# A change to a kernel

A Trainium2 kernel in raw Bass. Each change is traced through the code before it is run; then its result is given, and at the end why.

## The inputs

The reference program's inputs, by name, type and shape:

~~~text
x: float32 [512, 512]
src: int32 [16896]
dst: int32 [16896]
edge_type_2: int32 [16896]
L0_gnn_Wq: float32 [512, 512]
L0_gnn_bq: float32 [512]
L0_gnn_Wk: float32 [512, 512]
L0_gnn_bk: float32 [512]
L0_gnn_Wv: float32 [512, 512]
L0_gnn_bv: float32 [512]
L0_gnn_Wo: float32 [512, 512]
L0_gnn_bo: float32 [512]
L0_gnn_W1: float32 [512, 1024]
L0_gnn_b1: float32 [1024]
L0_gnn_W2: float32 [1024, 512]
L0_gnn_b2: float32 [512]
L0_gnn_g1: float32 [512]
L0_gnn_be1: float32 [512]
L0_gnn_g2: float32 [512]
L0_gnn_be2: float32 [512]
L1_gnn_lin_W: float32 [512, 512]
L1_gnn_lin_b: float32 [512]
L1_gnn_lin_a: float32 [512]
L1_gnn_conv_W1: float32 [2, 512, 512]
L1_gnn_conv_b1: float32 [2, 512]
L1_gnn_conv_a: float32 [2]
L1_gnn_conv_W2: float32 [2, 512, 512]
L1_gnn_conv_b2: float32 [2, 512]
L1_gnn_bn_gamma: float32 [2, 512]
L1_gnn_bn_beta: float32 [2, 512]
L2_gnn_W: float32 [512, 512]
L2_gnn_b: float32 [512]
L3_gnn_basis1: float32 [30, 512, 512]
L3_gnn_att1: float32 [2, 30]
L3_gnn_gate_w1: float32 [2, 512, 1]
L3_gnn_root1: float32 [512, 512]
L3_gnn_bias1: float32 [512]
L3_gnn_basis2: float32 [30, 512, 512]
L3_gnn_att2: float32 [2, 30]
L3_gnn_gate_w2: float32 [2, 512, 1]
L3_gnn_root2: float32 [512, 512]
L3_gnn_bias2: float32 [512]
~~~

## The kernel

This version passes the check below. Parts that the changes do not touch are left out, as marked.

~~~python
from contextlib import ExitStack
import concourse.bass as bass
import numpy as np
from concourse import mybir
F32 = mybir.dt.float32
F32R = mybir.dt.float32r
BF16 = mybir.dt.bfloat16
F16 = mybir.dt.float16
I32 = mybir.dt.int32
ALU = mybir.AluOpType
ACT = mybir.ActivationFunctionType
P = 128
N = 512
D = 512
C = D // P
HEADS = 8
HD = D // HEADS
EDGES = 16896
ECH = EDGES // P
LN_EPS = 1e-5
FIELDS = 2 * C
FBITS = 3
UNIT_BITS = FBITS * (FIELDS - 1)
TOO_MANY = 1.0e6
HOT = 16
NORM_AT, TURN_AT, FIRST_TILE, TILE_EVERY = 4, 12, 20, 9
TILE_LAG = 8
def act_hots(n):
    return n // 5 * 3 + (0, 0, 1, 1, 2)[n % 5]
def on_act(n):
    return act_hots(n + 1) > act_hots(n)
assert EDGES % P == 0 and FBITS * FIELDS <= 24
BASES = 30
RELS = 2
KB = C * BASES
Q = RELS * C
COLT = 4
UNITS = P // COLT
BATCH = 4
BATCHES = UNITS // BATCH
WEIGHTS = ("q", "k", "v", "o", "f1a", "f1b", "f2a", "f2b", "lin",
           "c1_0", "c2_0", "c1_1", "c2_1", "gcn", "root1", "root2")
WSLOTS = 4
LAST_READ = {"q": ("q_psum", C), "k": ("k_psum", C), "v": ("v_psum", C), "o": ("o_psum", C),
# ... lines 45 to 47 left out
ROWS = ("bv", "bo", "g1", "be1", "b2", "g2", "be2", "lin_b", "lin_a", "gcn_b", "bias1", "bias2")
RSLOTS = 6
COLS = {}
# ... lines 51 to 53 left out
NCOLS = sum(n for _, n in COLS.values())
def build(nc, x, src, dst, etype, weights, rows, cols, alphas, att, basis, scratch, out):
    with ExitStack() as ctx:
        def sb(name, shape, dt=F32):
            return ctx.enter_context(nc.sbuf_tensor(name, shape, dt))
        names = {}
        def sem(name):
            if name not in names:
                names[name] = ctx.enter_context(nc.semaphore(name))
            return names[name]
        bank = [ctx.enter_context(nc.psum_tensor(f"bank{i}", [P, N], F32)) for i in range(8)]
        def places(first, then):
            with ExitStack() as early:
                a = [early.enter_context(nc.sbuf_tensor(*t)) for t in first]
            return a + [ctx.enter_context(nc.sbuf_tensor(*t)) for t in then]
        xr = sb("xr", [P, C, D])
        hr = sb("hr", [P, C, D])
        hT = sb("hT", [P, C, D])
# ... lines 72 to 74 left out
        vr, adjT, G0_hi, G0_lo = places(
            [("vr", [P, C, D], F32), ("adjT", [P, C, N], F32)],
            [("G0_hi", [P, C, D], F32R), ("G0_lo", [P, C, D], F32R)])
        s01, gated0_hi, gated0_lo = places(
            [("s01", [P, 2 * C, D], F32)],
            [("gated0_hi", [P, C, D], F32R), ("gated0_lo", [P, C, D], F32R)])
# ... lines 81 to 89 left out
        softmax_tmp, mask, edge_i, dst_part, edge_f, edge_w, _, gated1_hi, gated1_lo = places(
            [("softmax_tmp", [P, C, N // 2], F32), ("mask", [P, C, N], BF16), ("edge_i", [P, 3, ECH], I32),
             ("dst_part", [P, 2, ECH], I32), ("edge_f", [P, 5, ECH], F32), ("edge_w", [P, ECH], I32),
             ("unused", [P, 2 * C * D - C * N // 2 - C * N // 2 - 11 * ECH], F32)],
            [("gated1_hi", [P, C, D], F32R), ("gated1_lo", [P, C, D], F32R)])
# ... lines 95 to 106 left out
        ones = sb("ones", [P, 1])
# ... lines 108 to 113 left out
        packed = adjT[:, 3, :].bitcast(I32)
        digits = s01[:, :, :].bitcast(I32)
        def col(name, i=0, n=1):
            at = COLS[name][0]
            return colsb[:, at + i:at + i + n]
        def row(name):
            return rring[:, ROWS.index(name) % RSLOTS, :]
        def weight(name):
            slot = WEIGHTS.index(name) % WSLOTS
            return (wring01 if slot < 2 else wring23)[:, slot % 2, :, :]
        def need_row(eng, name):
            i = ROWS.index(name)
            eng.wait_ge(sem(f"row_slot{i % RSLOTS}_loaded"), 16 * (i // RSLOTS + 1))
        def need_weight(eng, name):
            i = WEIGHTS.index(name)
            eng.wait_ge(sem(f"weight_slot{i % WSLOTS}_loaded"), 16 * (i // WSLOTS + 1))
        def st(use, c, a, b=None):
            return stat[:, use, c, a:(a + 1 if b is None else b)]
        def norms(use, c):
            return 2 * C + 2 * c + use - 1 if use in (2, 3) else use * C + c + 1
        def blk(t, c):
            return slice(c * t, (c + 1) * t)
        with nc.Block() as block:
# ... lines 137 to 140 left out
                sp.dma_start(xr[:, :, :], x).then_inc(sem("x_loaded"), 16)
# ... lines 142 to 159 left out
                        sp.wait_ge(sem("stage_ready"), (b + 1) * BATCH)
# ... lines 161 to 175 left out
                pool.memset(ones[:, :], 1.0).then_inc(sem("ones"), 1)
# ... lines 177 to 221 left out
            def _(act):
                def root(use, c):
                    act.wait_ge(sem("var_inverse"), norms(use, c))
                    act.activation(st(use, c, 9), st(use, c, 8), ACT.Sqrt).then_inc(sem("rstd"), 1)
                def relu_norm(use, c, done):
                    root(use, c)
                    act.wait_ge(sem(f"nbias{use}"), c + 1)
                    act.activation(hr[:, c, :], xr[:, c, :], ACT.Relu, scale=st(use, c, 9),
                                   bias=st(use, c, 10)).then_inc(sem(done), 1)
                def turn(done, dest, c):
                    act.wait_ge(sem(done + "_psum"), c + 1)
                    act.copy(dest[:, :, blk(P, c)],
                             bank[4 + c % 2][:, :].rearrange("p (f n) -> p f n", f=C)).then_inc(sem(done), 1)
                def take(done, dest, c, bias=0.0, func=ACT.Identity, b=None):
                    act.wait_ge(sem(done + "_psum"), c + 1)
                    act.activation(dest, bank[c % C][:, :], func, bias=bias).then_inc(sem(b or done), 1)
                def stage_units(first, n):
                    for u in range(first, first + n):
                        b = u // BATCH
                        act.wait_ge(sem("basis_used"), u + 1)
                        if b >= 2 and u % BATCH == 0:
                            act.wait_ge(sem(f"w_stored{b % 2}"), (b // 2) * COLT * 16)
                        act.copy(stage[:, b % 2, u % BATCH, :], bank[6 + u % 2][:, :]).then_inc(
                            sem("stage_ready"), 1)
                def qk_take(t):
                    which, c = divmod(t, C)
                    if which == 0:
                        act.wait_ge(sem("bq8"), 1)
                        act.wait_ge(sem("q_psum"), c + 1)
                        act.activation(qT[:, c, :], bank[c][:, :], ACT.Identity, scale=HD ** -0.5,
                                       bias=bq8[:, c:c + 1]).then_inc(sem("q"), 1)
                    else:
                        take("k", kT[:, c, :], c, col("bk", c))
                def distances(i):
                    n = my_chunks[i]
                    if i >= 2:
                        act.wait_ge(sem("act_hot_ready"), i - 1)
                    act.activation(distance[:, i % 2, :], iota[:, 0:P], ACT.Abs, scale=-1.0,
                                   bias=dst_lo[:, n:n + 1]).then_inc(sem("distance"), 1)
                my_chunks = [n for n in range(ECH) if on_act(n)]
                act.wait_ge(sem("edge_step"), 8)
                act.wait_ge(sem("iota"), 1)
                distances(0)
                for n in range(ECH):
                    if on_act(n):
                        i = act_hots(n)
                        if i + 1 < len(my_chunks):
# ... lines 269 to 271 left out
                            act.wait_ge(sem("hot_used"), n - HOT + 1)
                        act.activation(hot_d[:, n % HOT, :], distance[:, i % 2, :], ACT.Relu,
                                       scale=minus_w[:, n:n + 1], bias=weight_f[:, n:n + 1]).then_inc(
                                           sem("act_hot_ready"), 1)
                    if n == NORM_AT:
                        for c in range(C):
                            relu_norm(0, c, "h0")
                    if TURN_AT + 4 <= n < TURN_AT + 8:
                        turn("hT0", hT, n - TURN_AT - 4)
                    t, at = divmod(n - FIRST_TILE - TILE_LAG, TILE_EVERY)
                    if at == 0 and 0 <= t < 2 * C:
                        if t == 0:
                            act.wait_ge(sem("cols_loaded"), 32)
                        qk_take(t)
                act.wait_ge(sem("digits"), C)
                act.activation(cnt[:, 0, :, :], digits[:, 0:C, :], ACT.Copy,
                               accum_out=tally[:, 0:1]).then_inc(sem("counts0"), 1)
                for it in range(2 * C):
                    act.wait_ge(sem("centred"), it + 1)
                    sc = s01[:, (it % 2) * C:(it % 2 + 1) * C, :]
                    act.activation(sc, sc, ACT.Exp).then_inc(sem("exped"), 1)
                    stage_units(it * BATCH, BATCH)
                act.wait_ge(sem("pv_used"), 2 * C)
                for c in range(C):
                    act.copy(s0[:, c, :], bank[c][:, :]).then_inc(sem("ao"), 1)
                root(1, 0)
                root(1, 1)
                stage_units(32, 2)
                root(1, 2)
                root(1, 3)
                stage_units(34, 2)
                for c in range(C):
                    turn("h1T", hT, c)
                for t in range(2 * C):
                    take("ff1", s01[:, t, :], t, col("b1", t), ACT.Relu)
                stage_units(36, 2)
                for c in range(C):
                    root(2, c)
                    relu_norm(3, c, "h2")
                    if c == 1:
                        turn("hT2", hT, 0)
                        turn("hT2", hT, 1)
                stage_units(38, 2)
                turn("hT2", hT, 2)
                turn("hT2", hT, 3)
                def batch_norm(l, c):
                    root(4 + l, c)
                    act.wait_ge(sem(f"bnb{l}"), c + 1)
                    act.activation(s1[:, c, :], s1[:, c, :], ACT.Relu, scale=st(4 + l, c, 10),
                                   bias=st(4 + l, c, 11)).then_inc(sem(f"bn{l}"), 1)
                for c in range(C):
                    take("agg0", hT[:, c, :], c)
                for l in range(2):
# ... lines 325 to 330 left out
                    take(f"c2_{l}", s1[:, 2, :], 2, col("c2b", l * C + 2))
                    take(f"c2_{l}", s1[:, 3, :], 3, col("c2b", l * C + 3))
                    if l == 0:
                        stage_units(40, 2)
                        batch_norm(0, 2)
                        turn("x3", vr, 0)
                        batch_norm(0, 3)
# ... lines 338 to 341 left out
                        turn("x3", vr, 3)
                        take("agg1", hT[:, 2, :], 2)
                        take("agg1", hT[:, 3, :], 3)
                        stage_units(42, 2)
                    else:
                        stage_units(44, 1)
                        batch_norm(1, 2)
                        stage_units(45, 1)
                        batch_norm(1, 3)
                        stage_units(46, 4)
                act.wait_ge(sem("deg"), 1)
                act.activation(gcn_s[:, :, 2], gcn_s[:, :, 1], ACT.Sqrt).then_inc(sem("dinv"), 1)
                for c in range(C):
                    root(6, c)
                    act.wait_ge(sem("gcn_nb"), c + 1)
                    act.activation(hr[:, c, :], xr[:, c, :], ACT.Relu, scale=gcn_s[:, c, 3:4],
                                   bias=gcn_s[:, c, 4:5]).then_inc(sem("h_gcn"), 1)
                    if c == 1:
                        stage_units(50, 2)
                for c in range(C):
                    take("agg2", hT[:, c, :], c)
                stage_units(52, 2)
                def gates(layer, c):
                    act.wait_ge(sem("gates_psum"), layer * C + c + 1)
                    act.activation(gate[:, layer, c, :], bank[4 + c % 2][:, 0:RELS], ACT.Sigmoid).then_inc(
                        sem("sigmoid"), 1)
                def gated(layer, c):
                    act.wait_ge(sem("sigmoid"), layer * C + c + 1)
                    for rel, g in enumerate((gated0_hi, gated1_hi)):
                        act.activation(g[:, c, :], hr[:, c, :], ACT.Copy,
                                       scale=gate[:, layer, c, rel:rel + 1]).then_inc(sem("gated_hi"), 1)
                def G_hi(layer, rel):
                    for c in range(C):
                        act.wait_ge(sem(f"G{rel}_psum"), layer * C + c + 1)
                        act.copy((G0_hi, G1_hi)[rel][:, c, :], bank[c][:, :]).then_inc(sem("G_hi"), 1)
# ... lines 377 to 382 left out
                    act.copy(w_hi[:, blk(C, rel), :], qkw[:, blk(C, rel), :]).then_inc(sem("w_hi"), 1)
                relu_norm(7, 0, "h_rel0")
                relu_norm(7, 1, "h_rel0")
                stage_units(54, 2)
                turn("relT0", hT, 0)
                turn("relT0", hT, 1)
                stage_units(56, 2)
                relu_norm(7, 2, "h_rel0")
                stage_units(58, 2)
                relu_norm(7, 3, "h_rel0")
                gates(0, 0)
                gates(0, 1)
                gated(0, 0)
                gated(0, 1)
                stage_units(60, 2)
                turn("relT0", hT, 2)
                turn("relT0", hT, 3)
                stage_units(62, 2)
                gates(0, 2)
                gates(0, 3)
                gated(0, 2)
# ... lines 404 to 419 left out
            def _(dve):
                steps = [0]
                def step(ins):
                    steps[0] += 1
                    ins.then_inc(sem("dve_step"), 1)
                    return steps[0]
                def after(n):
                    dve.wait_ge(sem("dve_step"), n)
# ... lines 428 to 444 left out
                def one_hots(n):
                    if n >= HOT:
                        dve.wait_ge(sem("hot_used"), n - HOT + 1)
                    if not on_act(n):
                        dve.tensor_scalar(hot_d[:, n % HOT, :], iota[:, 0:P], dst_lo[:, n:n + 1],
                                          weight_f[:, n:n + 1], ALU.is_equal, ALU.mult).then_inc(
                                              sem("hot_ready"), 1)
                    dve.tensor_scalar(hot_s[:, n % HOT, :], iota[:, :], src_f[:, n:n + 1], None,
                                      ALU.is_equal).then_inc(sem("hot_ready"), 1)
                def norm_stats(use, t, c, width=1):
                    dve.bn_stats(st(use, c, 0, 6), t).then_inc(sem("dve_step"), 1)
                    steps[0] += 1
                    after(steps[0])
                    after(step(dve.bn_aggr(st(use, c, 6, 8), st(use, c, 0, 6))))
                    after(step(dve.tensor_scalar(st(use, c, 7), st(use, c, 7), LN_EPS, None, ALU.add)))
                    dve.reciprocal(st(use, c, 8), st(use, c, 7)).then_inc(sem("var_inverse"), 1)
                def nbias(use, c):
                    dve.wait_ge(sem("rstd"), norms(use, c))
                    dve.tensor_scalar(st(use, c, 10), st(use, c, 6), st(use, c, 9), -1.0, ALU.mult,
                                      ALU.mult).then_inc(sem(f"nbias{use}"), 1)
                def relu_norm_stats(use, ready):
                    for c in range(C):
                        if ready:
                            dve.wait_ge(sem(ready), c + 1)
                        norm_stats(use, xr[:, c, :], c)
                        nbias(use, c)
                dve.wait_ge(sem("cols_loaded"), 32)
                dve.tensor_scalar(bq8[:, :], col("bq", 0, C), HD ** -0.5, None, ALU.mult).then_inc(sem("bq8"), 1)
                for n in range(ECH):
                    one_hots(n)
                    if n == NORM_AT:
                        dve.wait_ge(sem("x_loaded"), 16)
                        relu_norm_stats(0, None)
                dve.wait_ge(sem("hot_used"), ECH)
                dve.tensor_scalar(packed, bank[7][:, :], 2.0 ** UNIT_BITS, None, ALU.mult).then_inc(
                    sem("packed"), 1)
                dve.reduce_max(tally[:, 2:3], bank[7][:, :], axis=mybir.AxisListType.X).then_inc(sem("packed"), 1)
                dve.wait_ge(sem("packed"), 2)
# ... lines 483 to 492 left out
                dve.wait_ge(sem("tally_step"), 1)
                dve.scalar_tensor_tensor(tally[:, 3:4], tally[:, 3:4], tally[:, 0:1], tally[:, 1:2], ALU.add,
                                         ALU.add).then_inc(sem("tally"), 1)
                need_row(dve, "bv")
                for c in range(C):
                    dve.wait_ge(sem("v_psum"), c + 1)
                    dve.tensor_tensor(vr[:, c, :], bank[c][:, :], row("bv"), ALU.add).then_inc(sem("v"), 1)
                dve.wait_ge(sem("tally_sum"), 1)
                dve.tensor_scalar(flag[:, :], bank[6][0:1, 0:1], float(EDGES), None, ALU.is_equal).then_inc(
                    sem("flag"), 1)
# ... lines 503 to 525 left out
                        sem("mask"), 1)
                NH = N // 2
                tmp = softmax_tmp
                def scores_of(it):
                    return s01[:, (it % 2) * C:(it % 2 + 1) * C, :].rearrange("p c (a n) -> p (c a) n", a=2)
                def take_scores(it):
                    half_n, m = divmod(it, C)
                    if it >= 2:
                        dve.wait_ge(sem("pv_used"), it - 1)
                    dve.wait_ge(sem("mask"), m + 1)
                    for q in range(4):
                        h0 = 4 * (q // 2) + q % 2
                        dve.wait_ge(sem("scores_psum"), it * 4 + q + 1)
                        dve.tensor_tensor(scores_of(it)[:, h0:h0 + 3:2, :],
                                          bank[4 + q % 2][:, :].rearrange("p (a n) -> p a n", a=2),
                                          mask[:, m, blk(NH, half_n)].unsqueeze(1).to_broadcast([P, 2, NH]),
                                          ALU.mult).then_inc(sem("scores"), 1)
                take_scores(0)
                need_row(dve, "bo")
                for it in range(2 * C):
                    sc = scores_of(it)
# ... lines 547 to 549 left out
                    after(step(dve.tensor_tensor(tmp[:, 0:4, :], sc[:, 0:4, :], sc[:, 4:8, :], ALU.max)))
                    after(step(dve.tensor_tensor(tmp[:, 0:2, :], tmp[:, 0:2, :], tmp[:, 2:4, :], ALU.max)))
                    after(step(dve.tensor_tensor(tmp[:, 0, :], tmp[:, 0, :], tmp[:, 1, :], ALU.max)))
                    dve.tensor_tensor(sc, sc, tmp[:, 0:1, :].to_broadcast([P, HEADS, NH]),
                                      ALU.subtract).then_inc(sem("centred"), 1)
                    if it + 1 < 2 * C:
                        take_scores(it + 1)
                    else:
                        for c in range(C):
                            dve.wait_ge(sem("hT0_psum"), c + 1)
                            dve.tensor_tensor(hr[:, c, :], hr[:, c, :], row("bo"), ALU.add).then_inc(
                                sem("h_plus_bo"), 1)
                    dve.wait_ge(sem("exped"), it + 1)
                    after(step(dve.tensor_tensor(tmp[:, 0:4, :], sc[:, 0:4, :], sc[:, 4:8, :], ALU.add)))
                    after(step(dve.tensor_tensor(tmp[:, 0:2, :], tmp[:, 0:2, :], tmp[:, 2:4, :], ALU.add)))
                    after(step(dve.tensor_tensor(tmp[:, 0, :], tmp[:, 0, :], tmp[:, 1, :], ALU.add)))
                    after(step(dve.reciprocal(tmp[:, 1, :], tmp[:, 0, :])))
                    dve.tensor_tensor(sc, sc, tmp[:, 1:2, :].to_broadcast([P, HEADS, NH]),
                                      ALU.mult).then_inc(sem("probs"), 1)
                def affine_norm(use, t, c, g, be, dest, done):
                    dve.wait_ge(sem("var_inverse"), norms(use, c))
                    after(step(dve.scalar_tensor_tensor(t, t, st(use, c, 6), row(g), ALU.subtract, ALU.mult)))
                    dve.wait_ge(sem("rstd"), norms(use, c))
                    dve.scalar_tensor_tensor(dest, t, st(use, c, 9), be, ALU.mult, ALU.add).then_inc(sem(done), 1)
# ... lines 574 to 596 left out
                    dve.wait_ge(sem("h0"), c + 1)
# ... lines 598 to 652 left out
                    dve.wait_ge(sem("gcn_psum"), c + 1)
# ... lines 654 to 681 left out
                dve.wait_ge(sem("gcn_psum"), C)
# ... lines 683 to 715 left out
            def _(pe):
                def turn(src, c, ready, done, free=None):
                    pe.wait_ge(sem(ready), c + 1)
                    if c >= 2:
                        pe.wait_ge(sem(done), c - 1)
                    elif free:
                        pe.wait_ge(sem(free), C)
                    for f in range(C):
                        mm = pe.transpose(bank[4 + c % 2][:, blk(P, f)], src[:, c, blk(P, f)], ident[:, :])
                    mm.then_inc(sem(done + "_psum"), 1)
                def units(first, n):
                    for u in range(first, first + n):
                        if u == 0:
                            pe.wait_ge(sem("att_loaded"), 16 * 2 * Q)
                        if u >= 2:
                            pe.wait_ge(sem("stage_ready"), u - 1)
                        pe.wait_ge(sem(f"basis{u % BATCH}_loaded"), 16 * (u // BATCH + 1))
                        for j in range(COLT):
                            mm = pe.matmul(bank[6 + u % 2][32 * j:32 * j + 32, :], attw[0:KB, u // UNITS, :],
                                           bring[0:KB, u % BATCH, j, :], start=True, stop=True,
                                           tile_position=(0, 32 * j))
                        mm.then_inc(sem("basis_used"), 1)
                IN_PAIRS = [(c, k) for pair in ((0, 1), (2, 3)) for k in range(C) for c in pair]
                BY_TILE = [(c, k) for c in range(C) for k in range(C)]
                ALL_BANKS = [(c, k) for k in range(C) for c in range(C)]
# ... lines 741 to 752 left out
                def stage_T(wname, rhs, ready, done, **kw):
                    need_weight(pe, wname)
                    w = weight(wname)
                    products(lambda k, c: w[:, k, blk(P, c)], lambda k, c: rhs[:, k, :], ready, done, **kw)
                def stage_row(wname, lhs, ready, done, **kw):
                    need_weight(pe, wname)
                    w = weight(wname)
                    products(lambda k, c: lhs[:, k, blk(P, c)], lambda k, c: w[:, k, :], ready, done, **kw)
                def aggregate(lhs, over, ready, done, **kw):
                    products(lambda k, c: lhs[:, k, blk(P, c)], lambda k, c: over[:, k, :], ready, done, **kw)
                def count(n):
                    pe.wait_ge(sem("hot_ready"), 2 * (n + 1) - act_hots(n + 1))
                    if on_act(n):
                        pe.wait_ge(sem("act_hot_ready"), act_hots(n + 1))
                    pe.matmul(bank[7][:, :], hot_d[:, n % HOT, :], hot_s[:, n % HOT, :], start=(n == 0),
                              stop=(n == ECH - 1)).then_inc(sem("hot_used"), 1)
                def qkv_tile(t):
                    which, c = divmod(t, C)
                    w = weight("qkv"[which])
                    if c == 0:
                        need_weight(pe, "qkv"[which])
                    if which:
                        pe.wait_ge(sem("qkv"[which - 1]), c + 1)
                    for k in range(C):
                        a, b = ((w[:, k, blk(P, c)], hT[:, k, :]) if which < 2 else
                                (hT[:, k, blk(P, c)], w[:, k, :]))
                        mm = pe.matmul(bank[c][:, :], a, b, start=(k == 0), stop=(k == C - 1))
                    mm.then_inc(sem("qkv"[which] + "_psum"), 1)
                first, every = FIRST_TILE, TILE_EVERY
                pe.wait_ge(sem("ident"), 1)
                for n in range(ECH):
                    count(n)
                    if TURN_AT <= n < TURN_AT + C:
                        turn(hr, n - TURN_AT, "h0", "hT0")
                    if n == first:
                        pe.wait_ge(sem("hT0"), C)
                    if n >= first and (n - first) % every == 0 and (n - first) // every < 3 * C:
                        qkv_tile((n - first) // every)
                for t in range((ECH - 1 - first) // every + 1, 3 * C):
                    qkv_tile(t)
                pe.wait_ge(sem("tally"), 1)
                pe.wait_ge(sem("ones"), 1)
                pe.matmul(bank[6][0:1, 0:1], tally[:, 3:4], ones[:, :], start=True, stop=True).then_inc(
                    sem("tally_sum"), 1)
                pe.wait_ge(sem("flag"), 1)
# ... lines 798 to 814 left out
                        for c in range(C):
                            mm = pe.matmul(bank[c][:, :], zeros[:, 0:P], zeros[:, :], start=False, stop=True)
                        mm.then_inc(sem("slow_counted"), 1)
                pe.wait_ge(sem("v"), C)
                NH = N // 2
                pe.wait_ge(sem("k"), C)
                pe.wait_ge(sem("cols_loaded"), 32)
                def scores(it):
                    half_n, m = divmod(it, C)
                    for q in range(4):
                        h0 = 4 * (q // 2) + q % 2
                        at = HD * (q % 2)
                        if it or q >= 2:
                            pe.wait_ge(sem("scores"), it * 4 + q - 1)
                        for a in range(2):
                            t = (h0 + 2 * a) // 2
                            mm = pe.matmul(bank[4 + q % 2][:, blk(NH, a)], kT[at:at + HD, t, blk(P, m)],
                                           qT[at:at + HD, t, blk(NH, half_n)], start=True, stop=True)
                        mm.then_inc(sem("scores_psum"), 1)
                scores(0)
                for it in range(2 * C):
                    if it + 1 < 2 * C:
                        scores(it + 1)
                    units(it * BATCH, BATCH)
                    half_n, m = divmod(it, C)
                    sc = s01[:, (it % 2) * C:(it % 2 + 1) * C, :].rearrange("p c (a n) -> p (c a) n", a=2)
                    pe.wait_ge(sem("probs"), it + 1)
# ... lines 842 to 844 left out
                                       sc[:, h, :], start=(m == 0), stop=(m == C - 1), skip_group_check=True)
                    mm.then_inc(sem("pv_used"), 1)
                stage_row("o", s0, "ao", "o_psum")
                units(32, 4)
                for c in range(C):
                    turn(vr, c, "h1", "h1T", "scores")
                pe.wait_ge(sem("h1T"), C)
# ... lines 852 to 858 left out
                for cs in ((0, 1), (2, 3)):
# ... lines 860 to 864 left out
                                           start=(k == 0), stop=(k == 2 * C - 1))
                            if k == 2 * C - 1:
                                mm.then_inc(sem("ff2_psum"), 1)
                    if cs == (0, 1):
                        units(36, 2)
                turn(hr, 0, "h2", "hT2", "adjT")
                turn(hr, 1, "h2", "hT2", "adjT")
                need_weight(pe, "lin")
                def lin_tile(c):
                    pe.wait_ge(sem("hT2"), c + 1)
                    pe.wait_ge(sem("x1"), c + 1)
                    for k in range(C):
                        mm = pe.matmul(bank[c][:, :], hT[:, k, blk(P, c)], weight("lin")[:, k, :],
                                       start=(k == 0), stop=(k == C - 1))
                    mm.then_inc(sem("lin_psum"), 1)
                lin_tile(0)
                lin_tile(1)
                units(38, 2)
                turn(hr, 2, "h2", "hT2")
                lin_tile(2)
                turn(hr, 3, "h2", "hT2")
                lin_tile(3)
                pe.wait_ge(sem("adjT"), C)
                aggregate(vr, adjT, "x2", "agg0_psum")
                stage_T("c1_0", hT, "agg0", "c1_0_psum")
                stage_T("c2_0", s0, "c1_0", "c2_0_psum")
                units(40, 2)
                for c in range(C):
                    turn(s1, c, "bn0", "x3", "hT2")
                    if c:
                        pe.wait_ge(sem("x3"), c)
                        aggregate(vr, adjT, None, "agg1_psum", order=BY_TILE, cs=(c - 1,))
                pe.wait_ge(sem("x3"), C)
                aggregate(vr, adjT, None, "agg1_psum", order=BY_TILE, cs=(C - 1,))
                units(42, 2)
                stage_T("c1_1", hT, "agg1", "c1_1_psum")
                stage_T("c2_1", s0, "c1_1", "c2_1_psum")
                units(44, 4)
                pe.wait_ge(sem("bn1"), C)
                pe.wait_ge(sem("x3"), C)
                for c in range(C):
# ... lines 906 to 908 left out
                        mm = pe.transpose(bank[4 + c % 2][:, blk(P, f)], s1[:, f, blk(P, c)], ident[:, :])
                    mm.then_inc(sem("x4_psum"), 1)
                    if c == 1:
                        units(48, 2)
                units(50, 2)
                aggregate(hr, adjT, "h_gcn", "agg2_psum")
                units(52, 2)
                stage_row("gcn", hT, "agg2", "gcn_psum", cs=(0, 1))
                units(54, 2)
                stage_row("gcn", hT, "agg2", "gcn_psum", cs=(2, 3))
                def gates(layer, c):
                    pe.wait_ge(sem(f"relT{layer}"), c + 1)
                    for k in range(C):
                        mm = pe.matmul(bank[4 + c % 2][:, 0:RELS], hT[:, k, blk(P, c)],
                                       col(f"gw{layer + 1}", k * RELS, RELS), start=(k == 0), stop=(k == C - 1))
                    mm.then_inc(sem("gates_psum"), 1)
                def G(layer, rel, ks):
                    parts = ((gated0_hi, gated0_lo), (gated1_hi, gated1_lo))[rel]
                    def rounds(dt, counts):
                        for k in ks:
                            pe.wait_ge(sem(f"gated{rel}"), layer * C + k + 1)
                            for f in range(C):
                                if k == 0 and (rel or layer):
                                    pe.wait_ge(sem("G0" if rel else "rel0_out"), (layer * C if rel else 0) + f + 1)
                                for i, g in enumerate(parts):
                                    mm = pe.matmul(bank[f][:, :], g[:, k, blk(P, f)].bitcast(dt),
                                                   counts[:, rel, k, :], start=(k == 0 and i == 0),
                                                   stop=(k == C - 1 and i == 1))
                                if k == C - 1:
                                    mm.then_inc(sem(f"G{rel}_psum"), 1)
                    with pe.If(fits < 1):
                        rounds(F32, cnt)
                    with pe.Else():
                        pe.wait_ge(sem("cnt_r"), RELS)
                        rounds(F32R, cnt_r)
# ... lines 944 to 957 left out
                def turn_rel(layer, ready, c, free):
                    if c >= 2:
                        pe.wait_ge(sem("sigmoid"), layer * C + c - 1)
                    turn(hr, c, ready, f"relT{layer}", free)
                turn_rel(0, "h_rel0", 0, "x5")
                turn_rel(0, "h_rel0", 1, "x5")
                units(56, 4)
                gates(0, 0)
                gates(0, 1)
                units(60, 2)
                turn_rel(0, "h_rel0", 2, None)
                turn_rel(0, "h_rel0", 3, None)
                units(62, 2)
                gates(0, 2)
                gates(0, 3)
                G(0, 0, range(C))
# ... lines 974 to 990 left out
def _chunked(w):
    return np.ascontiguousarray(w.reshape(C, P, -1).transpose(1, 0, 2))
def kernel(**inputs):
# ... lines 994 to 1020 left out
    args = [nc.dram_tensor(f"in_{k}", a.shape, mybir.dt.from_np(a.dtype), kind="ExternalInput").ap()
            for k, a in arrays.items()]
    scratch = nc.dram_tensor("w_scratch", (2, P, Q, D), F32, kind="Internal").ap()
    out = nc.dram_tensor("out_0", (P, C, D), F32, kind="ExternalOutput").ap()
# ... lines 1025 to 1028 left out
~~~

## The check

Each version is built for the chip and then run in the instruction-level simulator with its race detector on. The run must end, and the outputs must be finite and agree with the reference within bounds. A version can fail by a data race, a semaphore race, a deadlock, NaN or inf, wrong values, a read of memory that it has not written, or a refusal by the build. The simulator fills memory that was never written with NaN and refuses most reads of bytes that still belong to an earlier tile.

## Change 1, to the kernel above

~~~diff
--- before.py
+++ after.py
@@ -23,7 +23,7 @@
 UNIT_BITS = FBITS * (FIELDS - 1)
 TOO_MANY = 1.0e6
 HOT = 16
-NORM_AT, TURN_AT, FIRST_TILE, TILE_EVERY = 4, 12, 20, 9
+FIRST_TILE, TILE_EVERY = 2, 10
 TILE_LAG = 8
 def act_hots(n):
     return n // 5 * 3 + (0, 0, 1, 1, 2)[n % 5]
@@ -38,6 +38,7 @@
 UNITS = P // COLT
 BATCH = 4
 BATCHES = UNITS // BATCH
+EARLY_UNITS = 8
 WEIGHTS = ("q", "k", "v", "o", "f1a", "f1b", "f2a", "f2b", "lin",
            "c1_0", "c2_0", "c1_1", "c2_1", "gcn", "root1", "root2")
 WSLOTS = 4
@@ -235,8 +236,9 @@
                 def take(done, dest, c, bias=0.0, func=ACT.Identity, b=None):
                     act.wait_ge(sem(done + "_psum"), c + 1)
                     act.activation(dest, bank[c % C][:, :], func, bias=bias).then_inc(sem(b or done), 1)
-                def stage_units(first, n):
-                    for u in range(first, first + n):
+                unit = iter(range(2 * UNITS))
+                def stage_units(n):
+                    for u in (next(unit) for _ in range(n)):
                         b = u // BATCH
                         act.wait_ge(sem("basis_used"), u + 1)
                         if b >= 2 and u % BATCH == 0:
@@ -259,9 +261,17 @@
                     act.activation(distance[:, i % 2, :], iota[:, 0:P], ACT.Abs, scale=-1.0,
                                    bias=dst_lo[:, n:n + 1]).then_inc(sem("distance"), 1)
                 my_chunks = [n for n in range(ECH) if on_act(n)]
+                for c in range(C):
+                    root(0, c)
+                for c in range(C):
+                    act.wait_ge(sem("nbias0"), c + 1)
+                    act.activation(hr[:, c, :], xr[:, c, :], ACT.Relu, scale=st(0, c, 9),
+                                   bias=st(0, c, 10)).then_inc(sem("h0"), 1)
                 act.wait_ge(sem("edge_step"), 8)
                 act.wait_ge(sem("iota"), 1)
                 distances(0)
+                for c in range(C):
+                    turn("hT0", hT, c)
                 for n in range(ECH):
                     if on_act(n):
                         i = act_hots(n)
@@ -273,45 +283,41 @@
                         act.activation(hot_d[:, n % HOT, :], distance[:, i % 2, :], ACT.Relu,
                                        scale=minus_w[:, n:n + 1], bias=weight_f[:, n:n + 1]).then_inc(
                                            sem("act_hot_ready"), 1)
-                    if n == NORM_AT:
-                        for c in range(C):
-                            relu_norm(0, c, "h0")
-                    if TURN_AT + 4 <= n < TURN_AT + 8:
-                        turn("hT0", hT, n - TURN_AT - 4)
                     t, at = divmod(n - FIRST_TILE - TILE_LAG, TILE_EVERY)
                     if at == 0 and 0 <= t < 2 * C:
                         if t == 0:
                             act.wait_ge(sem("cols_loaded"), 32)
                         qk_take(t)
+                stage_units(4)
                 act.wait_ge(sem("digits"), C)
                 act.activation(cnt[:, 0, :, :], digits[:, 0:C, :], ACT.Copy,
                                accum_out=tally[:, 0:1]).then_inc(sem("counts0"), 1)
+                stage_units(EARLY_UNITS - 4)
                 for it in range(2 * C):
-                    act.wait_ge(sem("centred"), it + 1)
-                    sc = s01[:, (it % 2) * C:(it % 2 + 1) * C, :]
-                    act.activation(sc, sc, ACT.Exp).then_inc(sem("exped"), 1)
-                    stage_units(it * BATCH, BATCH)
+                    for half in range(2):
+                        act.wait_ge(sem("centred"), 2 * it + half + 1)
+                        sc = s01[:, (it % 2) * C + 2 * half:(it % 2) * C + 2 * half + 2, :]
+                        act.activation(sc, sc, ACT.Exp).then_inc(sem("exped"), 1)
+                    stage_units(BATCH)
                 act.wait_ge(sem("pv_used"), 2 * C)
                 for c in range(C):
                     act.copy(s0[:, c, :], bank[c][:, :]).then_inc(sem("ao"), 1)
                 root(1, 0)
                 root(1, 1)
-                stage_units(32, 2)
+                stage_units(2)
                 root(1, 2)
                 root(1, 3)
-                stage_units(34, 2)
+                stage_units(2)
                 for c in range(C):
                     turn("h1T", hT, c)
                 for t in range(2 * C):
                     take("ff1", s01[:, t, :], t, col("b1", t), ACT.Relu)
-                stage_units(36, 2)
                 for c in range(C):
                     root(2, c)
                     relu_norm(3, c, "h2")
                     if c == 1:
                         turn("hT2", hT, 0)
                         turn("hT2", hT, 1)
-                stage_units(38, 2)
                 turn("hT2", hT, 2)
                 turn("hT2", hT, 3)
                 def batch_norm(l, c):
@@ -331,7 +337,7 @@
                     take(f"c2_{l}", s1[:, 2, :], 2, col("c2b", l * C + 2))
                     take(f"c2_{l}", s1[:, 3, :], 3, col("c2b", l * C + 3))
                     if l == 0:
-                        stage_units(40, 2)
+                        stage_units(2)
                         batch_norm(0, 2)
                         turn("x3", vr, 0)
                         batch_norm(0, 3)
@@ -342,13 +348,13 @@
                         turn("x3", vr, 3)
                         take("agg1", hT[:, 2, :], 2)
                         take("agg1", hT[:, 3, :], 3)
-                        stage_units(42, 2)
+                        stage_units(2)
                     else:
-                        stage_units(44, 1)
+                        stage_units(1)
                         batch_norm(1, 2)
-                        stage_units(45, 1)
+                        stage_units(1)
                         batch_norm(1, 3)
-                        stage_units(46, 4)
+                        stage_units(4)
                 act.wait_ge(sem("deg"), 1)
                 act.activation(gcn_s[:, :, 2], gcn_s[:, :, 1], ACT.Sqrt).then_inc(sem("dinv"), 1)
                 for c in range(C):
@@ -357,10 +363,10 @@
                     act.activation(hr[:, c, :], xr[:, c, :], ACT.Relu, scale=gcn_s[:, c, 3:4],
                                    bias=gcn_s[:, c, 4:5]).then_inc(sem("h_gcn"), 1)
                     if c == 1:
-                        stage_units(50, 2)
+                        stage_units(2)
                 for c in range(C):
                     take("agg2", hT[:, c, :], c)
-                stage_units(52, 2)
+                stage_units(2)
                 def gates(layer, c):
                     act.wait_ge(sem("gates_psum"), layer * C + c + 1)
                     act.activation(gate[:, layer, c, :], bank[4 + c % 2][:, 0:RELS], ACT.Sigmoid).then_inc(
@@ -383,21 +389,19 @@
                     act.copy(w_hi[:, blk(C, rel), :], qkw[:, blk(C, rel), :]).then_inc(sem("w_hi"), 1)
                 relu_norm(7, 0, "h_rel0")
                 relu_norm(7, 1, "h_rel0")
-                stage_units(54, 2)
                 turn("relT0", hT, 0)
                 turn("relT0", hT, 1)
-                stage_units(56, 2)
+                stage_units(2)
                 relu_norm(7, 2, "h_rel0")
-                stage_units(58, 2)
+                stage_units(2)
                 relu_norm(7, 3, "h_rel0")
                 gates(0, 0)
                 gates(0, 1)
                 gated(0, 0)
                 gated(0, 1)
-                stage_units(60, 2)
+                stage_units(2)
                 turn("relT0", hT, 2)
                 turn("relT0", hT, 3)
-                stage_units(62, 2)
                 gates(0, 2)
                 gates(0, 3)
                 gated(0, 2)
@@ -462,19 +466,25 @@
                     dve.wait_ge(sem("rstd"), norms(use, c))
                     dve.tensor_scalar(st(use, c, 10), st(use, c, 6), st(use, c, 9), -1.0, ALU.mult,
                                       ALU.mult).then_inc(sem(f"nbias{use}"), 1)
-                def relu_norm_stats(use, ready):
-                    for c in range(C):
-                        if ready:
-                            dve.wait_ge(sem(ready), c + 1)
-                        norm_stats(use, xr[:, c, :], c)
-                        nbias(use, c)
+                def take_v(c):
+                    if c == 0:
+                        need_row(dve, "bv")
+                    dve.wait_ge(sem("v_psum"), c + 1)
+                    dve.tensor_tensor(vr[:, c, :], bank[c][:, :], row("bv"), ALU.add).then_inc(sem("v"), 1)
+                dve.wait_ge(sem("x_loaded"), 16)
+                for c in range(C):
+                    norm_stats(0, xr[:, c, :], c)
+                for c in range(C):
+                    nbias(0, c)
                 dve.wait_ge(sem("cols_loaded"), 32)
                 dve.tensor_scalar(bq8[:, :], col("bq", 0, C), HD ** -0.5, None, ALU.mult).then_inc(sem("bq8"), 1)
                 for n in range(ECH):
                     one_hots(n)
-                    if n == NORM_AT:
-                        dve.wait_ge(sem("x_loaded"), 16)
-                        relu_norm_stats(0, None)
+                    t, at = divmod(n - FIRST_TILE - TILE_LAG, TILE_EVERY)
+                    if at == 0 and 2 * C <= t < 3 * C:
+                        take_v(t - 2 * C)
+                for t in range(max(2 * C, (ECH - 1 - FIRST_TILE - TILE_LAG) // TILE_EVERY + 1), 3 * C):
+                    take_v(t - 2 * C)
                 dve.wait_ge(sem("hot_used"), ECH)
                 dve.tensor_scalar(packed, bank[7][:, :], 2.0 ** UNIT_BITS, None, ALU.mult).then_inc(
                     sem("packed"), 1)
@@ -493,10 +503,6 @@
                 dve.wait_ge(sem("tally_step"), 1)
                 dve.scalar_tensor_tensor(tally[:, 3:4], tally[:, 3:4], tally[:, 0:1], tally[:, 1:2], ALU.add,
                                          ALU.add).then_inc(sem("tally"), 1)
-                need_row(dve, "bv")
-                for c in range(C):
-                    dve.wait_ge(sem("v_psum"), c + 1)
-                    dve.tensor_tensor(vr[:, c, :], bank[c][:, :], row("bv"), ALU.add).then_inc(sem("v"), 1)
                 dve.wait_ge(sem("tally_sum"), 1)
                 dve.tensor_scalar(flag[:, :], bank[6][0:1, 0:1], float(EDGES), None, ALU.is_equal).then_inc(
                     sem("flag"), 1)
@@ -528,19 +534,21 @@
                 tmp = softmax_tmp
                 def scores_of(it):
                     return s01[:, (it % 2) * C:(it % 2 + 1) * C, :].rearrange("p c (a n) -> p (c a) n", a=2)
-                def take_scores(it):
+                def take_scores(it, half):
                     half_n, m = divmod(it, C)
-                    if it >= 2:
+                    if it >= 2 and half == 0:
                         dve.wait_ge(sem("pv_used"), it - 1)
-                    dve.wait_ge(sem("mask"), m + 1)
-                    for q in range(4):
+                    if it < C:
+                        dve.wait_ge(sem("mask"), m + 1)
+                    for q in range(2 * half, 2 * half + 2):
                         h0 = 4 * (q // 2) + q % 2
                         dve.wait_ge(sem("scores_psum"), it * 4 + q + 1)
                         dve.tensor_tensor(scores_of(it)[:, h0:h0 + 3:2, :],
                                           bank[4 + q % 2][:, :].rearrange("p (a n) -> p a n", a=2),
                                           mask[:, m, blk(NH, half_n)].unsqueeze(1).to_broadcast([P, 2, NH]),
                                           ALU.mult).then_inc(sem("scores"), 1)
-                take_scores(0)
+                take_scores(0, 0)
+                take_scores(0, 1)
                 need_row(dve, "bo")
                 for it in range(2 * C):
                     sc = scores_of(it)
@@ -550,20 +558,25 @@
                     after(step(dve.tensor_tensor(tmp[:, 0:4, :], sc[:, 0:4, :], sc[:, 4:8, :], ALU.max)))
                     after(step(dve.tensor_tensor(tmp[:, 0:2, :], tmp[:, 0:2, :], tmp[:, 2:4, :], ALU.max)))
                     after(step(dve.tensor_tensor(tmp[:, 0, :], tmp[:, 0, :], tmp[:, 1, :], ALU.max)))
-                    dve.tensor_tensor(sc, sc, tmp[:, 0:1, :].to_broadcast([P, HEADS, NH]),
-                                      ALU.subtract).then_inc(sem("centred"), 1)
+                    for half in range(2):
+                        heads = sc[:, 4 * half:4 * half + 4, :]
+                        dve.tensor_tensor(heads, heads, tmp[:, 0:1, :].to_broadcast([P, 4, NH]),
+                                          ALU.subtract).then_inc(sem("centred"), 1)
                     if it + 1 < 2 * C:
-                        take_scores(it + 1)
+                        take_scores(it + 1, 0)
                     else:
                         for c in range(C):
                             dve.wait_ge(sem("hT0_psum"), c + 1)
                             dve.tensor_tensor(hr[:, c, :], hr[:, c, :], row("bo"), ALU.add).then_inc(
                                 sem("h_plus_bo"), 1)
-                    dve.wait_ge(sem("exped"), it + 1)
+                    dve.wait_ge(sem("exped"), 2 * it + 2)
                     after(step(dve.tensor_tensor(tmp[:, 0:4, :], sc[:, 0:4, :], sc[:, 4:8, :], ALU.add)))
                     after(step(dve.tensor_tensor(tmp[:, 0:2, :], tmp[:, 0:2, :], tmp[:, 2:4, :], ALU.add)))
                     after(step(dve.tensor_tensor(tmp[:, 0, :], tmp[:, 0, :], tmp[:, 1, :], ALU.add)))
-                    after(step(dve.reciprocal(tmp[:, 1, :], tmp[:, 0, :])))
+                    n = step(dve.reciprocal(tmp[:, 1, :], tmp[:, 0, :]))
+                    if it + 1 < 2 * C:
+                        take_scores(it + 1, 1)
+                    after(n)
                     dve.tensor_tensor(sc, sc, tmp[:, 1:2, :].to_broadcast([P, HEADS, NH]),
                                       ALU.mult).then_inc(sem("probs"), 1)
                 def affine_norm(use, t, c, g, be, dest, done):
@@ -723,10 +736,13 @@
                     for f in range(C):
                         mm = pe.transpose(bank[4 + c % 2][:, blk(P, f)], src[:, c, blk(P, f)], ident[:, :])
                     mm.then_inc(sem(done + "_psum"), 1)
-                def units(first, n):
-                    for u in range(first, first + n):
+                unit = iter(range(2 * UNITS))
+                def units(n):
+                    for u in (next(unit) for _ in range(n)):
                         if u == 0:
                             pe.wait_ge(sem("att_loaded"), 16 * 2 * Q)
+                        if u == 1:
+                            pe.wait_ge(sem("packed"), 2)
                         if u >= 2:
                             pe.wait_ge(sem("stage_ready"), u - 1)
                         pe.wait_ge(sem(f"basis{u % BATCH}_loaded"), 16 * (u // BATCH + 1))
@@ -780,18 +796,20 @@
                     mm.then_inc(sem("qkv"[which] + "_psum"), 1)
                 first, every = FIRST_TILE, TILE_EVERY
                 pe.wait_ge(sem("ident"), 1)
+                for c in range(C):
+                    turn(hr, c, "h0", "hT0")
                 for n in range(ECH):
                     count(n)
-                    if TURN_AT <= n < TURN_AT + C:
-                        turn(hr, n - TURN_AT, "h0", "hT0")
                     if n == first:
                         pe.wait_ge(sem("hT0"), C)
                     if n >= first and (n - first) % every == 0 and (n - first) // every < 3 * C:
                         qkv_tile((n - first) // every)
                 for t in range((ECH - 1 - first) // every + 1, 3 * C):
                     qkv_tile(t)
+                pe.wait_ge(sem("ones"), 1)
+                units(4)
                 pe.wait_ge(sem("tally"), 1)
-                pe.wait_ge(sem("ones"), 1)
+                pe.wait_ge(sem("stage_ready"), 4)
                 pe.matmul(bank[6][0:1, 0:1], tally[:, 3:4], ones[:, :], start=True, stop=True).then_inc(
                     sem("tally_sum"), 1)
                 pe.wait_ge(sem("flag"), 1)
@@ -815,6 +833,7 @@
                         for c in range(C):
                             mm = pe.matmul(bank[c][:, :], zeros[:, 0:P], zeros[:, :], start=False, stop=True)
                         mm.then_inc(sem("slow_counted"), 1)
+                units(EARLY_UNITS - 4)
                 pe.wait_ge(sem("v"), C)
                 NH = N // 2
                 pe.wait_ge(sem("k"), C)
@@ -835,7 +854,7 @@
                 for it in range(2 * C):
                     if it + 1 < 2 * C:
                         scores(it + 1)
-                    units(it * BATCH, BATCH)
+                    units(BATCH)
                     half_n, m = divmod(it, C)
                     sc = s01[:, (it % 2) * C:(it % 2 + 1) * C, :].rearrange("p c (a n) -> p (c a) n", a=2)
                     pe.wait_ge(sem("probs"), it + 1)
@@ -845,7 +864,7 @@
                                        sc[:, h, :], start=(m == 0), stop=(m == C - 1), skip_group_check=True)
                     mm.then_inc(sem("pv_used"), 1)
                 stage_row("o", s0, "ao", "o_psum")
-                units(32, 4)
+                units(4)
                 for c in range(C):
                     turn(vr, c, "h1", "h1T", "scores")
                 pe.wait_ge(sem("h1T"), C)
@@ -865,8 +884,6 @@
                                            start=(k == 0), stop=(k == 2 * C - 1))
                             if k == 2 * C - 1:
                                 mm.then_inc(sem("ff2_psum"), 1)
-                    if cs == (0, 1):
-                        units(36, 2)
                 turn(hr, 0, "h2", "hT2", "adjT")
                 turn(hr, 1, "h2", "hT2", "adjT")
                 need_weight(pe, "lin")
@@ -879,7 +896,6 @@
                     mm.then_inc(sem("lin_psum"), 1)
                 lin_tile(0)
                 lin_tile(1)
-                units(38, 2)
                 turn(hr, 2, "h2", "hT2")
                 lin_tile(2)
                 turn(hr, 3, "h2", "hT2")
@@ -888,7 +904,7 @@
                 aggregate(vr, adjT, "x2", "agg0_psum")
                 stage_T("c1_0", hT, "agg0", "c1_0_psum")
                 stage_T("c2_0", s0, "c1_0", "c2_0_psum")
-                units(40, 2)
+                units(2)
                 for c in range(C):
                     turn(s1, c, "bn0", "x3", "hT2")
                     if c:
@@ -896,10 +912,10 @@
                         aggregate(vr, adjT, None, "agg1_psum", order=BY_TILE, cs=(c - 1,))
                 pe.wait_ge(sem("x3"), C)
                 aggregate(vr, adjT, None, "agg1_psum", order=BY_TILE, cs=(C - 1,))
-                units(42, 2)
+                units(2)
                 stage_T("c1_1", hT, "agg1", "c1_1_psum")
                 stage_T("c2_1", s0, "c1_1", "c2_1_psum")
-                units(44, 4)
+                units(4)
                 pe.wait_ge(sem("bn1"), C)
                 pe.wait_ge(sem("x3"), C)
                 for c in range(C):
@@ -909,13 +925,11 @@
                         mm = pe.transpose(bank[4 + c % 2][:, blk(P, f)], s1[:, f, blk(P, c)], ident[:, :])
                     mm.then_inc(sem("x4_psum"), 1)
                     if c == 1:
-                        units(48, 2)
-                units(50, 2)
+                        units(2)
+                units(2)
                 aggregate(hr, adjT, "h_gcn", "agg2_psum")
-                units(52, 2)
-                stage_row("gcn", hT, "agg2", "gcn_psum", cs=(0, 1))
-                units(54, 2)
-                stage_row("gcn", hT, "agg2", "gcn_psum", cs=(2, 3))
+                units(2)
+                stage_row("gcn", hT, "agg2", "gcn_psum")
                 def gates(layer, c):
                     pe.wait_ge(sem(f"relT{layer}"), c + 1)
                     for k in range(C):
@@ -961,13 +975,12 @@
                     turn(hr, c, ready, f"relT{layer}", free)
                 turn_rel(0, "h_rel0", 0, "x5")
                 turn_rel(0, "h_rel0", 1, "x5")
-                units(56, 4)
+                units(4)
                 gates(0, 0)
                 gates(0, 1)
-                units(60, 2)
+                units(2)
                 turn_rel(0, "h_rel0", 2, None)
                 turn_rel(0, "h_rel0", 3, None)
-                units(62, 2)
                 gates(0, 2)
                 gates(0, 3)
                 G(0, 0, range(C))
~~~

### Trace

1. Hunks in order.
 - Constants: `FIRST_TILE, TILE_EVERY = 2, 10`; `NORM_AT` and `TURN_AT` go; `EARLY_UNITS = 8`.
 - ACT: `stage_units(n)` draws from an iterator (stage, banks 6/7, `stage_ready`); norm 0 and `turn("hT0")` move ahead of the edge loop (hr, hT, banks 4/5); 4+4 early units; Exp in halves (`centred`, `exped` now 16); unit counts moved.
 - DVE: `relu_norm_stats` removed; norm 0 moved ahead; `take_v` inside the edge loop (vr, banks 0-3, `v`); `take_scores(it, half)`; the subtract is split.
 - PE: `units(n)` from an iterator; `packed` wait at u=1; hT0 turns moved; 4 units before the tally, 4 after the slow path; the gcn call is merged.

2. Norm 0. DVE runs `norm_stats(0, ...)` four times, raising `var_inverse` to 4, then `nbias(0, c)` waits `rstd` >= c+1. ACT runs four `root(0, c)`, waiting `var_inverse` >= `norms(0, c)` = c+1, then waits `nbias0` >= c+1. Could the two wait on each other? ACT's roots precede its `nbias0` waits, and DVE's statistics precede its `rstd` waits; none needs the edge loop. `x_loaded` >= 16 still precedes bn_stats, and ACT's read of xr follows `nbias0`. No cycle.

3. hT0 turns. PE waits `h0` c+1, and for c=2,3 also `hT0` c-1, before refilling bank 4 or 5. ACT turns after `distances(0)`, whose waits are `edge_step` and `iota`; ACT's first hot comes after. PE's `count(0)` follows the four turns, so hots cannot be needed by them. Before tile 0 at n=2 PE waits `hT0` >= 4. Closed there.

4. Tiles with ECH=132. PE tile t runs at n = 2+10t: 2, 12, ..., 112 for t=11; the tail range starts at 129//10+1 = 13, so it is empty. ACT takes q/k tile t at n = 10+10t: 10 to 80. DVE takes v at t=8..11: n = 90, 100, 110, 120; its tail range(13, 12) is empty.
 Does HOT=16 stall it? At n=90 DVE has issued hots through 90, and PE needs only count 82 before v tile 0; ACT can run to its own chunk 81 because PE has passed 65. The lag is 8 against 16 slots. At t=8 PE waits `k` >= 1, which ACT gives at n=50. Bank 0 passes q to k to v by `pe.wait_ge(sem("qkv"[which - 1]), c + 1)`.

5. vr is now written from n=90. The printed `places` call overlays vr only with G0, used much later. `need_row(dve, "bv")` at c=0 still covers the row. Next writers of banks 0-3 are the slow path and PV: PE waits `tally` and then `flag`, both issued later on DVE, and `v` >= C before the scores. The PSUM page says VectorE's queue is strict FIFO; the slow path additionally follows a `flag` that DVE issues after waiting on PE. PV itself has the direct `v` wait.

6. Early units and bank 7. u=0 writes bank 6, which no printed line uses earlier. u=1 would overwrite the counts in bank 7: DVE's multiply and `reduce_max` each increment `packed`, and PE waits 2. Do lines 483-492 read bank 7 again? They are left out; the printed digits come from `packed`, an SBUF view. u=2 waits `stage_ready` 1, u=3 waits 2.
 The tally matmul then writes bank 6 with start=True. The Trainium skill's PSUM page says such a start clears written bits over the whole bank in the quadrants that the matmul writes, while collisions go by bank and quadrant. `pe.wait_ge(sem("stage_ready"), 4)` means ACT has read units 0-3, so nothing is in use. DVE's read at `flag` ends before PE passes `flag`, and u=4 comes after. Orderly.

7. Cycle among ACT, DVE and PE here? ACT stages 0-3, which need PE's u=0..3 and `packed`; then `digits`, `counts0`. DVE reaches digits without units. `tally` follows, PE sums, DVE flags, PE runs 4-7, ACT stages 4-7 after `counts0`. Each arrow points forward. The basis loads' own guards sit in lines left out.

8. Unit totals. ACT: 8 + 32 = 40; +2+2 = 44; +2+2 = 48; +1+1+4 = 54; +2 = 56; +2 = 58; +2+2+2 = 64. PE: 8 + 32 = 40; +4 = 44; +2+2 = 48; +4 = 52; +2+2 = 56; +2 = 58; +4+2 = 64. Both equal 2*UNITS = 64, so neither iterator runs dry.
 Matching order: after x3 both stand at 48; PE issues 48-51, ACT stages 48, 49 and four more, PE supplies 52-53 at c == 1. At the end PE issues 58-61 and ACT stages 58-59, norm 2, 60-61; PE issues 62-63 after gates(0,1), ACT stages them after `gated(0, 1)`. u=61 needs `stage_ready` 60, given before ACT's norm 2; u=63 needs 62, given earlier too.

9. Does moving units earlier starve them of basis loads? Units 32-39 now run at it=6,7, ahead of "o". If their loads stood behind a weight load that waits `o_psum`, PE would stop. The queue that loads the basis and its order (lines 142-159, 161-175) are left out; no printed line shows such an order. Progress never falls behind the old one (44 against 36 after "o"), so stores are not late. ACT's `w_stored` wait follows b computed from u, as needed.

10. Softmax, it=0. DVE takes both halves, so `scores` = 4. PE `scores(1)`: q=0 needs 3, q=1 needs 4, q=2 needs 5, q=3 needs 6. DVE subtracts twice, then `take_scores(1, 0)` gives 5 and 6; PE's q=2,3 run; DVE's second half waits `scores_psum` 7, 8 after the reciprocal. PE waits `probs` only after `scores(1)` and its units. Units 8-11 need ACT's staging, which follows Exp of it=0, and that Exp needs only both subtracts. No loop of waits.
 A middle trip, it=3: half 0 of it=4 waits `pv_used` >= 3 before overwriting slot 0; half 1 follows on DVE. Mask for it=4 was waited for at it=0. Last, it=7: no take; `exped` >= 16 equals 8*2.

11. Halves. Heads 4*half..+3 are chunks 2*half and 2*half+1, matching ACT's slice. ACT waits 2*it+half+1. tmp is rewritten only after `exped` >= 2*it+2, hence after both subtracts; the moved scores do not touch tmp; `after(n)` guards the reciprocal's result.

12. gcn: `products` is left out; agg2 to gcn now has the same call form as agg0 to c1_0 with the same banks and hT, and `gcn_psum` still ends at C. `relu_norm_stats` has no printed remaining caller.

13. No fault follows from the printed lines. The riskiest new access is u=1 overwriting bank 7, closed by `pe.wait_ge(sem("packed"), 2)`; the tally's bank 6 is closed by the `stage_ready` 4 wait. The remaining doubt is a deadlock from the unseen basis and weight load order. The forecast is a pass.

Verdict before the run: it passes the check (chance of passing: 68 in 100).

### Result

The version passed the check.

## Why change 1 passed

A near version failed with a data race:

~~~text
PsumBankConflict: PSUM bank conflict (core 0): DVE READ(bank7) and the earlier PE WRITE(bank7) both use PSUM bank 7, partitions 0-31, and nothing orders them: the earlier instruction is PE instruction #201 and engine DVE is only synchronized with PE instructions through #196.
Prior Instruction I-3050 :  PE Matmult wait:S[basis1_loaded]>=16 out=[dt.float32@bank7_set:[[512, 32], [1, 512]]] in=[dt.float32@bring_set+2048:[[8192, 120], [1, 512]], dt.float32@attw_set:[[64, 120], [1, 32]]] start_tensor_calc=True stop_tensor_calc=True tile_size=(128, 32) tile_position=(0, 0) 
[cut]
~~~

From that version to this one:

~~~diff
--- before.py
+++ after.py
@@ -742,4 +742,6 @@
                         if u == 0:
                             pe.wait_ge(sem("att_loaded"), 16 * 2 * Q)
+                        if u == 1:
+                            pe.wait_ge(sem("packed"), 2)
                         if u >= 2:
                             pe.wait_ge(sem("stage_ready"), u - 1)
~~~

The version could most easily have broken at bank 7. The edge counts accumulate there: `count(n)` runs `pe.matmul(bank[7][:, :], ...)`, and DVE then reads the bank twice, in the multiply into `packed` and in `reduce_max`. Change 1 puts `units(4)` ahead of the `tally` wait, and unit 1 writes `bank[6 + u % 2]`, which is bank 7. The `stage_ready` waits begin at `if u >= 2`, so they do not hold unit 1. The line that does is `pe.wait_ge(sem("packed"), 2)`, and both DVE reads increment `packed`.

The near version lacks only those two lines. Its message names a DVE read of bank 7 and an earlier PE write, I-3050, which waits `basis1_loaded` and has `tile_position=(0, 0)`: unit 1, column tile 0. DVE was ordered with PE only through #196, while the write is #201. Unit 0's four matmuls plus this one are five after #196, so #196 is likely the last count, the one DVE awaits through `hot_used`.

The deciding rule is in the message and on the PSUM page: two engines on one bank and quadrant must be ordered. Before change 1, the first unit stood after PE's `tally` and `flag` waits, which DVE meets only after both reads.

On a chip. No chip run of this version is shown, and a pass in the simulator leaves that open.

The trace in hindsight. The forecast was right, and step 6 decided it: PE waits `packed` at 2 before unit 1. Its open question, whether lines 483-492 read bank 7 again, rested on left-out lines; the clean run reports no such conflict. Step 9's doubt about the basis load order also rested on left-out lines, and the run ended without a deadlock. Step 12 leaned on `products`, which is left out. Recounted: units 8 + 32 + 4 + 2 + 2 + 4 + 2 + 2 + 2 + 4 + 2 = 64 on PE; ACT tiles at n = 10 to 80; v at 90 to 120; `exped` 16.

To carry over. When PE work is moved ahead of a wait that had covered another engine's reads of the same PSUM bank, check that the first write to each bank has its own wait on the last of those reads; a ring's own waits may start only at its third use.
